# A change to a kernel

A Trainium2 kernel in raw Bass. Each change is traced through the code before it is run; then its result is given, and at the end why.

## The inputs

The reference program's inputs, by name, type and shape:

~~~text
x: float32 [16, 112, 512]
ctx_2048: float32 [16, 375, 512]
mask_BxSxS2_ff0: float32 [16, 112, 375]
L0_xattn_Wq: float32 [512, 512]
L0_xattn_bq: float32 [512]
L0_xattn_Wk: float32 [512, 512]
L0_xattn_bk: float32 [512]
L0_xattn_Wv: float32 [512, 512]
L0_xattn_bv: float32 [512]
L0_ffn_w_up_q: int32 [2048, 512]
L0_ffn_w_up_scale: float32 [2048, 8]
L0_ffn_b_up: float32 [2048]
L0_ffn_w_up_lora_a: float32 [512, 16]
L0_ffn_w_up_lora_b: float32 [16, 2048]
L0_ffn_w_down_q: int32 [512, 2048]
L0_ffn_w_down_scale: float32 [512, 32]
L0_ffn_b_down: float32 [512]
L0_ffn_w_down_lora_a: float32 [2048, 16]
L0_ffn_w_down_lora_b: float32 [16, 512]
~~~

## The kernel

This version passes the check below. Parts that the changes do not touch are left out, as marked.

~~~python
from contextlib import ExitStack
import concourse.bass as bass
from concourse import mybir
ALU = mybir.AluOpType
ACT = mybir.ActivationFunctionType
F32 = mybir.dt.float32
F32R = mybir.dt.float32r
I32 = mybir.dt.int32
P = 128
B, S, E = 16, 112, 512
CTX = 263
KEYS = S + CTX
KPAD = KEYS + 1
VROWS = 3 * P - S
H, R = 2048, 16
KT_E = E // P
GB = 4
GS = GB * S
GROUPS = B // GB
HT = H // P
CHUNK = 512
TILES = B * S // P
CT = CHUNK // P
FULL = TILES // CT
REST = TILES - FULL * CT
EPS = 1e-5
SCALE = float(E) ** -0.5
ZERO_POINT = 7.5
EARLY = 2
PASSES = ((0, 0), (0, 1), (1, 0))
def build(nc, x, mask, ctx_k, ctx_v, w_qkv, b_qk, b_v, up_q, up_s, b_up, down_q, down_s, b_down,
          lora, y_mid, y_mid_rows, out):
    with ExitStack() as ctx:
        base = nc.sbuf_base
        class Map:
            def __init__(self, at):
                self.at = at
            def sb(self, name, shape, dt):
                size = 4
                for n in shape[1:]:
                    size *= n
                t = nc.alloc_sbuf_tensor_at(name, shape, dt, offset=self.at)
                self.at += (size + 31) // 32 * 32
                return t
        base = (base + 31) // 32 * 32
        m = Map(base)
        ident = m.sb("ident", [P, P], F32)
# ... lines 48 to 70 left out
        xT = [m.sb(f"xT{h}", [P, KT_E, GS], F32R) for h in range(2)]
# ... lines 72 to 76 left out
        wv_split = [m.sb(f"wv_split{h}", [P, KT_E, E], F32R) for h in range(2)]
# ... lines 78 to 91 left out
        m = Map(phase_at)
        q_int = m.sb("q_int", [P, 2, 2, E], I32)
        w_real = m.sb("w_real", [P, 2, 2, E], F32)
        up_w = [[m.sb(f"up_w{n}_{h}", [P, KT_E, P], F32R) for h in range(2)] for n in range(EARLY)]
        down_w = [[m.sb(f"down_w{n}_{h}", [P, E], F32R) for h in range(2)] for n in range(EARLY)]
        assert m.at <= rows_at
        m = Map(rows_at)
# ... lines 99 to 101 left out
        assert m.at <= rest_at - 4 * GB * E
        y_in = Map(rest_at - 4 * GB * E).sb("y_in", [P, CT, E], F32)
        m = Map(rest_at)
        hid_high.append(m.sb("hid_high1", [P, CHUNK], F32R))
        hid_low = [m.sb(f"hid_low{n}", [P, CHUNK], F32R) for n in range(2)]
        hidT = [hid_high, hid_low]
        for n in range(EARLY, HT):
            up_w.append([m.sb(f"up_w{n}_{h}", [P, KT_E, P], F32R) for h in range(2)])
            down_w.append([m.sb(f"down_w{n}_{h}", [P, E], F32R) for h in range(2)])
        assert m.at <= nc.sbuf_usable_end, m.at
        ps = ctx.enter_context(nc.psum_tensor("ps", [P, 8, 512], F32))
        QK, LN_T, V_NEW, SCORES, P_T, AV = 0, 2, 3, 4, 5, 6
        LORA_UP, LORA_DOWN, HID, ACC = 0, 1, 3, (5, 6, 7, 2)
        Z_FIRST, Z_LATER = (7, 2), (0, 1)
        def sem(name):
            return ctx.enter_context(nc.semaphore(name))
        s_x = [sem(f"s_x{n}") for n in range(GB)]
        s_xres = [sem(f"s_xres{n}") for n in range(2)]
        s_kctx = [sem(f"s_kctx{n}") for n in range(GB)]
        s_vctx = [sem(f"s_vctx{n}") for n in range(2)]
        s_mask = [sem(f"s_mask{n}") for n in range(2)]
        s_wk = [sem(f"s_wk{n}") for n in range(KT_E)]
        s_w = {n: sem(f"s_w{n}") for n in (0, 2)}
# ... lines 125 to 128 left out
        s_res = [sem(f"s_res{n}") for n in range(CT)]
        s_q = [sem(f"s_q{n}") for n in range(2)]
        s_out = [sem(f"s_out{n}") for n in range(CT)]
        xt_t = sem("xt_t")
        kproj = sem("kproj")
        qproj = sem("qproj")
        vproj = sem("vproj")
        scored = sem("scored")
        p_t = sem("p_t")
        av_done = sem("av_done")
        z_t = sem("z_t")
        lora_up_done = sem("lora_up_done")
        lora_down_done = sem("lora_down_done")
        up_done = sem("up_done")
        down_done = sem("down_done")
# ... lines 144 to 157 left out
        hid_real = sem("hid_real")
        hid_hi = sem("hid_hi")
        wk_lo = sem("wk_lo")
        w_lo = sem("w_lo")
        lora_lo = sem("lora_lo")
        bq_ready = sem("bq_ready")
# ... lines 164 to 168 left out
        k_lo = sem("k_lo")
        v_evac = sem("v_evac")
        v_lo = sem("v_lo")
        maxed = sem("maxed")
        soft = sem("soft")
        inv = sem("inv")
        p_lo = sem("p_lo")
        y_done = sem("y_done")
        z_lo = sem("z_lo")
        up_step = sem("up_step")
        down_step = sem("down_step")
        up_real = sem("up_real")
        down_real = sem("down_real")
        up_lo = sem("up_lo")
        down_lo = sem("down_lo")
        hid_lo = sem("hid_lo")
        out_done = sem("out_done")
        const_step = sem("const_step")
        const_ready = sem("const_ready")
        pads = sem("pads")
        lora_zero = sem("lora_zero")
        root = sem("root")
        res_ready = sem("res_ready")
        block = ctx.enter_context(nc.Block())
        LAST = GROUPS - 1
        def groups(eng, body):
            body(0, True, False)
            with eng.Fori(1, LAST) as g:
                body(g, False, False)
            body(LAST, False, True)
        def chunks(eng, body):
            body(0, CT, CT, True)
            with eng.Fori(1, FULL - 1) as c:
                body(c, CT, CT, False)
            body(FULL - 1, CT, REST, False)
            body(FULL, REST, 0, False)
        UP_A, UP_B, DOWN_A, DOWN_B = 0, E, E + H, E + 2 * H
        @block.sync
        def _(sp):
            def load_x(b, slot):
                sp.dma_start(x_in[0:S, slot, :], x[b]).then_inc(s_x[slot], 16)
            def load_mask(b, slot):
                sp.dma_start(mask_sb[0:S, slot, 0:KEYS], mask[b]).then_inc(s_mask[slot], 16)
            def load_k(b, i):
                sp.dma_start(k_raw[:, i, :, S:KEYS], ctx_k[b]).then_inc(s_kctx[i], 16)
            def load_v(b, slot):
                sp.dma_start(v_raw[S:P, slot, 0, :], ctx_v[b, 0:P - S, :]).then_inc(s_vctx[slot], 16)
                sp.dma_start(v_raw[:, slot, 1:3, :],
                             ctx_v[b, P - S:VROWS, :].rearrange("(t p) e -> p t e", p=P)).then_inc(s_vctx[slot], 16)
            def load_res(b, slot):
                sp.dma_start(x_res[0:S, slot, :], x[b]).then_inc(s_xres[slot], 16)
# ... lines 220 to 245 left out
            def group(g, first, last):
# ... lines 247 to 256 left out
                for i in range(GB):
# ... lines 258 to 268 left out
                    if not (first and i == 0) and not (last and i > 0):
                        sp.wait_ge(k_lo, b)
                        load_k(b + GB - 1, (i - 1) % GB)
                    if last and i < EARLY:
                        if i == 0:
                            sp.wait_ge(qproj, GROUPS * KT_E)
                        load_w(i)
            def load_y(t, slot):
                sp.dma_start(y_in[:, slot, :], y_mid_rows[bass.ts(t, P), :]).then_inc(s_y[slot], 16)
            def load_w(n):
                k = n % 2
                sp.dma_start(q_int[:, k, 0, :], up_q[n]).then_inc(s_q[k], 16)
                sp.dma_start(q_int[:, k, 1, :], down_q[n]).then_inc(s_q[k], 16)
                for half in range(2):
                    rows = slice(half * (P // 2), (half + 1) * (P // 2))
                    sp.dma_start(w_real[rows, k, 0, :], up_s[half, n].partition_broadcast(P // 2)).then_inc(s_q[k], 16)
                    sp.dma_start(w_real[rows, k, 1, :], down_s[half, n].partition_broadcast(P // 2)).then_inc(s_q[k], 16)
            groups(sp, group)
            def next_rows(c, following):
                for j in range(following):
                    sp.wait_ge(z_t, c * CT + j + 1)
                    load_y(c * CT + CT + j, j)
            for n in range(EARLY, HT):
                if n == 4:
                    for k in range(2):
                        sp.wait_ge(s_ymid[k], 16 * (B // 2))
                    next_rows(0, CT)
                sp.wait_ge(up_lo, n - 1)
                sp.wait_ge(down_lo, n - 1)
                load_w(n)
            def chunk(c, tiles, following, first):
                if first:
                    sp.wait_ge(lora_up_done, HT)
                    sp.wait_ge(lora_down_done, HT)
                else:
                    next_rows(c, following)
                for j in range(tiles):
                    if not first:
                        sp.wait_ge(s_out[j], 16 * c)
                    sp.dma_start(y_res[:, j, :], y_mid_rows[bass.ts(c * CT + j, P), :]).then_inc(s_res[j], 16)
# ... lines 309 to 312 left out
        def _(pool):
            pool.memset(ident[:], 0.0).then_inc(const_step, 1)
            pool.memset(minus_half[:], -0.5).then_inc(const_step, 1)
            pool.wait_ge(const_step, 2)
            pool.affine_select(out=ident[:], in_=ident[:], compare_op=ALU.not_equal, fill=1.0, base=0,
                               pattern=[[-1, P]], channel_multiplier=1).then_inc(const_ready, 1)
            pool.memset(lora_raw[:], 0.0).then_inc(lora_zero, 1)
            pool.memset(k_raw[:, :, :, KEYS:KPAD], 0.0).then_inc(pads, 1)
            pool.memset(probs[:, :, KEYS:3 * P], 0.0).then_inc(pads, 1)
            def inv_root(n, slot, rows):
                pool.wait_ge(stats, n + 1)
                pool.tensor_tensor(rstd[0:rows, slot, :], var_eps[0:rows, slot, :], minus_half[0:rows, :],
                                   ALU.pow).then_inc(root, 1)
            for b in range(GB):
                inv_root(b, b % 2, S)
            def store_mid(b, slot):
                pool.wait_ge(y_done, b + 1)
                pool.dma_start(y_mid[b], y_out[0:S, slot, :]).then_inc(s_ymid[slot], 16)
            def group(g, first, last):
                if not first:
                    store_mid(g * GB - 2, 0)
                for i in range(GB):
                    if i == 2 and not first:
                        store_mid(g * GB - 1, 1)
                    inv_root(g * GB + GB + i, i % 2, P if last else S)
                for i in range(GB - 2):
                    store_mid(g * GB + i, i % 2)
            groups(pool, group)
            store_mid(B - 2, 0)
            store_mid(B - 1, 1)
            def chunk(c, tiles, following, first):
                for j in range(following):
                    inv_root(c * CT + (B + CT + j), j % 2, P)
                for j in range(tiles):
                    pool.wait_ge(s_res[j], 16 * c + 16)
                    pool.tensor_tensor(y_res[:, j, :], y_res[:, j, :], bdown_row[:], ALU.add).then_inc(res_ready, 1)
                for j in range(tiles):
                    pool.wait_ge(out_done, c * CT + j + 1)
                    pool.dma_start(out[bass.ts(c * CT + j, P), :], y_res[:, j, :]).then_inc(s_out[j], 16)
            chunks(pool, chunk)
        @block.scalar
        def _(act):
            def w_high(which):
                act.wait_ge(s_w[which], 16)
                high = wv_split[0][:] if which == 2 else qk_split[0][:, which, :, :]
                act.activation(high.rearrange("p k f -> p (k f)"), w_stage[:, which, :],
                               ACT.Copy, scale=SCALE if which == 0 else 1.0).then_inc(w_hi, 1)
            def xt_evacuate(b, i):
                act.wait_ge(xt_t, b + 1)
                act.activation(xT_next[:, :, i * S:(i + 1) * S],
                               ps[:, LN_T, 0:KT_E * S].rearrange("p (k s) -> p k s", k=KT_E),
                               ACT.Copy).then_inc(xt_evac, 1)
            def v_high(b, half_b, slot):
                act.wait_ge(v_evac, b + 1)
                act.wait_ge(s_vctx[slot], half_b * 32 + 32)
                act.wait_ge(av_done, b)
                act.activation(v_split[0][:], v_raw[:, slot, :, :], ACT.Copy).then_inc(v_hi, 1)
            def v_high_first():
                act.wait_ge(v_evac, 1)
                act.wait_ge(s_vctx[0], 32)
                act.activation(v_split[0][:], v_raw[:, 0, :, :], ACT.Copy).then_inc(v_hi, 1)
            def p_high(b, first):
                act.wait_ge(p_t, b + 1)
                if not first:
                    act.wait_ge(av_done, b)
                act.activation(pT[0][:].rearrange("p t s -> p (t s)"), ps[:, P_T, 0:3 * S],
                               ACT.Copy).then_inc(p_hi, 1)
            def k_high(g, i, first):
                b = g * GB + i
                act.wait_ge(k_evac, g * KT_E + KT_E)
                act.wait_ge(s_kctx[i], 16 * g + 16)
                if first and i == 0:
                    act.wait_ge(pads, 2)
                else:
                    act.wait_ge(scored, b)
                act.activation(kT[0][:], k_raw[:, i, :, :], ACT.Copy).then_inc(k_hi, 1)
# ... lines 389 to 393 left out
            def group(g, first, last):
                for k in range(KT_E):
                    if first and k == 0:
                        act.wait_ge(xt_evac, GB)
                    elif k == 0:
                        act.wait_ge(xt_evac, g * GB + GB)
                        act.wait_ge(vproj, g * GB)
                    act.activation(xT[0][:, k, :], xT_next[:, k, :], ACT.Copy).then_inc(xt_hi, 1)
                if not first:
                    v_high(g * GB - 1, g * 2 - 1, 1)
                    p_high(g * GB - 1, False)
                for f in range(KT_E):
                    if first and f < 2:
                        w_high(2 * f)
                    elif first:
                        if f == 2:
                            act.wait_ge(s_lora_in, 64)
                            act.wait_ge(wk_lo, KT_E)
                            act.wait_ge(w_lo, 2)
                        cols = slice((f - 2) * (E + H), (f - 1) * (E + H))
                        act.activation(lora_w[:, cols], lora_raw[:, cols], ACT.Copy).then_inc(lora_hi, 1)
# ... lines 415 to 425 left out
                for f in range(KT_E):
                    act.wait_ge(qproj, g * KT_E + f + 1)
                    act.activation(qT[0][:, f, :], ps[:, QK + f % 2, 0:GS], ACT.Identity,
                                   bias=bq_scaled[:, f:f + 1]).then_inc(q_hi, 1)
                    if not last:
# ... lines 431 to 433 left out
                for i in range(GB):
                    b = g * GB + i
                    if i == 1 and first:
                        v_high_first()
                        p_high(0, True)
                    elif i > 0:
                        v_high(b - 1, g * 2 + (i - 1) // 2, (i - 1) % 2)
                        p_high(b - 1, False)
                    if i < GB - 1:
                        k_high(g, i + 1, first)
# ... lines 444 to 447 left out
                    act.activation(probs[0:S, i % 2, 0:KEYS], logits[0:S, i % 2, 0:KEYS], ACT.Exp,
                                   bias=minus_max[0:S, i % 2, :],
                                   accum_out=row_sum[0:S, i % 2, :]).then_inc(exp_done, 1)
                    if last and 1 <= i <= EARLY:
                        up_high(i - 1)
                        down_high(i - 1)
            def z_high(t, j, banks):
                act.wait_ge(z_t, t + 1)
                act.activation(zT[0][:, :, j * P:(j + 1) * P],
                               ps[:, banks[j % 2], :].rearrange("p (k s) -> p k s", k=KT_E),
                               ACT.Copy).then_inc(z_hi, 1)
            def hidden(c, n, width, first):
                act.wait_ge(up_done, c * HT + n + 1)
                if not (first and n == 0):
                    act.wait_ge(hid_lo, c * HT + n)
                act.activation(hid_raw[:, 0:width], ps[:, HID + n % 2, 0:width], ACT.Relu,
                               bias=bup_col[:, n:n + 1]).then_inc(hid_real, 1)
                if not (first and n < 2):
                    act.wait_ge(down_done, c * HT + n - 1)
                act.activation(hidT[0][n % 2][:, 0:width], ps[:, HID + n % 2, 0:width], ACT.Relu,
                               bias=bup_col[:, n:n + 1]).then_inc(hid_hi, 1)
            def up_high(n):
                act.wait_ge(up_real, n + 1)
                act.activation(up_w[n][0][:].rearrange("p k h -> p (k h)"), w_real[:, n % 2, 0, :],
                               ACT.Copy).then_inc(up_hi, 1)
            def down_high(n):
                act.wait_ge(down_real, n + 1)
                act.activation(down_w[n][0][:], w_real[:, n % 2, 1, :], ACT.Copy).then_inc(down_hi, 1)
            groups(act, group)
            for j in range(2):
                z_high(j, j, Z_FIRST)
            p_high(B - 1, False)
            for j in range(2, CT):
                z_high(j, j, Z_FIRST)
            v_high(B - 1, B // 2 - 1, 1)
            def chunk(c, tiles, following, first):
                for n in range(HT):
                    if first and n + EARLY < HT:
                        if n == 1:
                            act.wait_ge(y_done, B)
                            for k in range(2):
                                act.wait_ge(s_ymid[k], 16 * (B // 2))
                        up_high(n + EARLY)
                    hidden(c, n, tiles * P, first)
                    if first and n + EARLY < HT:
                        down_high(n + EARLY)
                for j in range(following):
                    if j == 0:
                        act.wait_ge(up_done, c * HT + HT)
                    z_high(c * CT + CT + j, j, Z_LATER)
            chunks(act, chunk)
        @block.vector
        def _(dve):
            def ln_stats(n, src, slot, rows):
                dve.bn_stats(bn_raw[0:rows, slot, :], src).then_inc(stats_step, 1)
                dve.wait_ge(stats_step, 2 * n + 1)
                dve.memset(gate[:], 0.0)
                dve.bn_aggr(mean_var[0:rows, slot, :], bn_raw[0:rows, slot, :]).then_inc(stats_step, 1)
                dve.wait_ge(stats_step, 2 * n + 2)
                dve.tensor_scalar(var_eps[0:rows, slot, :], mean_var[0:rows, slot, 1:2], EPS, None,
                                  ALU.add).then_inc(stats, 1)
            def ln_apply(n, dst, src, slot, rows):
                dve.wait_ge(root, n + 1)
                dve.tensor_scalar(dst, src, mean_var[0:rows, slot, 0:1], rstd[0:rows, slot, :],
                                  ALU.subtract, ALU.mult).then_inc(norm, 1)
            def x_stats(g, i):
                dve.wait_ge(s_x[i], g * 16 + 16)
                ln_stats(g * GB + i, x_in[0:S, i, :], i % 2, S)
            def x_apply(b, i, fresh):
                if not fresh:
                    dve.wait_ge(xt_t, b - 1)
                ln_apply(b, x_norm[0:S, i % 2, :], x_in[0:S, i, :], i % 2, S)
            def w_low(which, n):
                dve.wait_ge(w_hi, n + 1)
                hi, lo = ((wv_split[h][:] if which == 2 else qk_split[h][:, which, :, :]).rearrange("p k f -> p (k f)")
                          for h in range(2))
                hi = hi.bitcast(F32)
                dve.scalar_tensor_tensor(lo, w_stage[:, which, :], SCALE if which == 0 else 1.0, hi,
                                         ALU.mult, ALU.subtract).then_inc(w_lo, 1)
            for b in range(0, GB, 2):
                x_stats(0, b)
# ... lines 529 to 531 left out
            for k in range(KT_E):
                dve.wait_ge(wk_hi, k + 1)
                dve.tensor_tensor(qk_split[1][:, 1, k, :], w_stage[:, 1, k * E:(k + 1) * E],
                                  qk_split[0][:, 1, k, :].bitcast(F32), ALU.subtract).then_inc(wk_lo, 1)
            def v_evacuate(b, slot, fresh):
                dve.wait_ge(vproj, b + 1)
                if not fresh:
                    dve.wait_ge(v_lo, b - 1)
                dve.tensor_tensor(v_raw[0:S, slot, 0, :], ps[0:S, V_NEW, :], bv_row[0:S, :],
                                  ALU.add).then_inc(v_evac, 1)
            def v_low(b, slot):
                dve.wait_ge(v_hi, b + 1)
                dve.tensor_tensor(v_split[1][:], v_raw[:, slot, :, :], v_split[0][:].bitcast(F32),
                                  ALU.subtract).then_inc(v_lo, 1)
            def p_low(b):
                dve.wait_ge(p_hi, b + 1)
                dve.tensor_tensor(pT[1][:].rearrange("p t s -> p (t s)"), ps[:, P_T, 0:3 * S],
                                  pT[0][:].rearrange("p t s -> p (t s)").bitcast(F32),
                                  ALU.subtract).then_inc(p_lo, 1)
            def k_low(b, i):
                dve.wait_ge(k_hi, b + 1)
                dve.tensor_tensor(kT[1][:], k_raw[:, i, :, :], kT[0][:].bitcast(F32),
                                  ALU.subtract).then_inc(k_lo, 1)
            def softmax_shift(b, half_b, slot, fresh):
                dve.wait_ge(scored, b + 1)
                dve.wait_ge(s_mask[slot], half_b * 16 + 16)
                if not fresh:
                    dve.wait_ge(exp_done, b - 1)
                dve.memset(gate[:], 0.0)
                dve.tensor_tensor_reduce(logits[0:S, slot, 0:KEYS], ps[0:S, SCORES, 0:KEYS],
                                         mask_sb[0:S, slot, 0:KEYS], 1.0, -3.0e38, ALU.add, ALU.max,
                                         row_max[0:S, slot, :]).then_inc(maxed, 1)
                dve.wait_ge(maxed, b + 1)
                dve.tensor_scalar(minus_max[0:S, slot, :], row_max[0:S, slot, :], -1.0, None,
                                  ALU.mult).then_inc(soft, 1)
            def attended(b, half_b, slot, fresh):
                dve.wait_ge(exp_done, b + 1)
                dve.reciprocal(inv_sum[0:S, slot, :], row_sum[0:S, slot, :]).then_inc(inv, 1)
                dve.wait_ge(inv, b + 1)
                dve.wait_ge(av_done, b + 1)
                dve.wait_ge(s_xres[slot], half_b * 16 + 16)
                if not fresh:
                    dve.wait_ge(s_ymid[slot], half_b * 16)
                dve.scalar_tensor_tensor(y_out[0:S, slot, :], ps[0:S, AV, :], inv_sum[0:S, slot, :],
                                         x_res[0:S, slot, :], ALU.mult, ALU.add).then_inc(y_done, 1)
            def lora_low(half):
                dve.wait_ge(lora_hi, half + 1)
                a, b, na, nb = ((UP_A, UP_B, E, H), (DOWN_A, DOWN_B, H, E))[half]
                for at, rows, n in ((a, slice(64, 128), na), (b, slice(32, 64), nb), (b, slice(96, 128), nb)):
                    part = lora_w[rows, at:at + n]
                    low = dve.tensor_tensor(part, lora_raw[rows, at:at + n], part.bitcast(F32), ALU.subtract)
                low.then_inc(lora_lo, 1)
            def rows_stats(g, i, last):
                if last:
                    y_stats(i, 16, i % 2, i)
                else:
                    x_stats(g + 1, i)
            def rows_apply(g, i, last):
                if last:
                    y_apply(i, i % 2, i)
                else:
                    x_apply(g * GB + GB + i, i, False)
            def group(g, first, last):
                for k in range(KT_E):
                    dve.wait_ge(xt_hi, g * KT_E + k + 1)
                    dve.tensor_tensor(xT[1][:, k, :], xT_next[:, k, :], xT[0][:, k, :].bitcast(F32),
                                      ALU.subtract).then_inc(xt_lo, 1)
                if first:
                    w_low(0, 0)
                    w_low(2, 1)
                    dve.wait_ge(s_bias, 64)
                    dve.tensor_scalar(bq_scaled[:], bqk_col[:, 0:KT_E], SCALE, None, ALU.mult).then_inc(bq_ready, 1)
                else:
                    attended(g * GB - 2, g * 2 - 1, 0, False)
                    v_low(g * GB - 1, 1)
                    p_low(g * GB - 1)
# ... lines 608 to 611 left out
                if first:
                    lora_low(0)
                else:
                    attended(g * GB - 1, g * 2 - 1, 1, False)
                k_low(g * GB, 0)
                rows_stats(g, 2, last)
                rows_stats(g, 3, last)
                for f in range(KT_E):
                    dve.wait_ge(q_hi, g * KT_E + f + 1)
                    dve.scalar_tensor_tensor(qT[1][:, f, :], ps[:, QK + f % 2, 0:GS], bq_scaled[:, f:f + 1],
                                             qT[0][:, f, :].bitcast(F32), ALU.add, ALU.subtract).then_inc(q_lo, 1)
                    if f < 2:
                        rows_apply(g, 2 + f, last)
                if first:
                    lora_low(1)
                for i in range(GB):
                    b = g * GB + i
                    if i > 0:
                        v_low(b - 1, (i - 1) % 2)
                        p_low(b - 1)
                    softmax_shift(b, g * 2 + i // 2, i % 2, first and i < 2)
                    if i < GB - 1:
                        k_low(b + 1, i + 1)
                    v_evacuate(b, i % 2, first and i < 2)
                    if 0 < i < GB - 1:
                        attended(b - 1, g * 2, i - 1, first)
                    if last and 1 <= i <= EARLY:
                        prepare(i - 1)
            def y_stats(t, c16, slot, j):
                dve.wait_ge(s_y[j], c16)
                ln_stats(t + B, y_in[:, j, :], slot, P)
            def y_apply(t, slot, j):
                ln_apply(t + B, y_in[:, j, :], y_in[:, j, :], slot, P)
            def z_low(t, j, banks):
                dve.wait_ge(z_hi, t + 1)
                dve.tensor_tensor(zT[1][:, :, j * P:(j + 1) * P],
                                  ps[:, banks[j % 2], :].rearrange("p (k s) -> p k s", k=KT_E),
                                  zT[0][:, :, j * P:(j + 1) * P].bitcast(F32), ALU.subtract).then_inc(z_lo, 1)
            def prepare(n):
                k = n % 2
                dve.wait_ge(s_q[k], 96 * (n // 2) + 96)
                for part, bank, step, real, product in ((0, LORA_UP, up_step, up_real, lora_up_done),
                                                        (1, LORA_DOWN, down_step, down_real, lora_down_done)):
                    w = w_real[:, k, part, :]
                    dve.scalar_tensor_tensor(w, q_int[:, k, part, :], -ZERO_POINT, w,
                                             ALU.add, ALU.mult).then_inc(step, 1)
                    dve.wait_ge(step, n + 1)
                    dve.wait_ge(product, n + 1)
                    dve.tensor_tensor(w, ps[:, bank, :], w, ALU.add).then_inc(real, 1)
                dve.wait_ge(up_hi, n + 1)
                dve.tensor_tensor(up_w[n][1][:].rearrange("p k h -> p (k h)"), w_real[:, k, 0, :],
                                  up_w[n][0][:].rearrange("p k h -> p (k h)").bitcast(F32),
                                  ALU.subtract).then_inc(up_lo, 1)
                dve.wait_ge(down_hi, n + 1)
                dve.tensor_tensor(down_w[n][1][:], w_real[:, k, 1, :], down_w[n][0][:].bitcast(F32),
                                  ALU.subtract).then_inc(down_lo, 1)
            groups(dve, group)
            for j in range(2):
                z_low(j, j, Z_FIRST)
            attended(B - 2, B // 2 - 1, 0, False)
            p_low(B - 1)
            for j in range(2, CT):
                z_low(j, j, Z_FIRST)
            v_low(B - 1, 1)
            def chunk(c, tiles, following, first):
                for n in range(HT):
                    if first and n + EARLY < HT:
                        prepare(n + EARLY)
                    if first and n == 0:
                        attended(B - 1, B // 2 - 1, 1, False)
                    if n % 2 == 0 and n >= HT // 2 and (n - HT // 2) // 2 < following:
                        j = (n - HT // 2) // 2
                        y_stats(c * CT + (CT + j), 16 * c + 32, j % 2, j)
                    dve.wait_ge(hid_hi, c * HT + n + 1)
                    if not (first and n < 2):
                        dve.wait_ge(down_done, c * HT + n - 1)
                    dve.tensor_tensor(hidT[1][n % 2][:, 0:tiles * P], hid_raw[:, 0:tiles * P],
                                      hidT[0][n % 2][:, 0:tiles * P].bitcast(F32), ALU.subtract).then_inc(hid_lo, 1)
                    if n % 2 == 0 and n >= HT // 2 and (n - HT // 2) // 2 < following:
                        j = (n - HT // 2) // 2
                        y_apply(c * CT + (CT + j), j % 2, j)
                for j in range(following):
                    z_low(c * CT + (CT + j), j, Z_LATER)
                for j in range(tiles):
                    dve.wait_ge(down_done, c * HT + HT)
                    dve.wait_ge(res_ready, c * CT + j + 1)
                    dve.tensor_tensor(y_res[:, j, :], ps[:, ACC[j], :], y_res[:, j, :], ALU.add).then_inc(out_done, 1)
            chunks(dve, chunk)
        @block.tensor
        def _(pe):
            def product(dst, lhs, rhs, steps, done=None):
                n = len(PASSES) * steps
                for s in range(steps):
                    for a, b in PASSES:
                        i = s * len(PASSES) + PASSES.index((a, b))
                        last = pe.matmul(dst, lhs(a, s), rhs(b, s), start=(i == 0), stop=(i == n - 1))
                if done is not None:
                    last.then_inc(done, 1)
            def x_transpose(b, slot, fresh):
                pe.wait_ge(norm, b + 1)
                if not fresh:
                    pe.wait_ge(xt_evac, b)
                for k in range(KT_E):
                    last = pe.transpose(ps[:, LN_T, k * S:(k + 1) * S], x_norm[0:S, slot, k * P:(k + 1) * P],
                                        ident[0:S, 0:S])
                last.then_inc(xt_t, 1)
            def p_transpose(b, slot, fresh):
                pe.wait_ge(exp_done, b + 1)
                if fresh:
                    pe.wait_ge(pads, 2)
                else:
                    pe.wait_ge(p_lo, b)
                for t in range(3):
                    last = pe.transpose(ps[:, P_T, t * S:(t + 1) * S], probs[0:S, slot, t * P:(t + 1) * P],
                                        ident[0:S, 0:S])
                last.then_inc(p_t, 1)
            def attend(b, fresh):
                pe.wait_ge(p_lo, b + 1)
                pe.wait_ge(v_lo, b + 1)
                if not fresh:
                    pe.wait_ge(y_done, b)
                product(ps[0:S, AV, :], lambda h, t: pT[h][:, t, :], lambda h, t: v_split[h][:, t, :], 3, av_done)
            pe.wait_ge(const_ready, 1)
            for b in range(GB):
                x_transpose(b, b % 2, b == 0)
            def group(g, first, last):
                for which, done in ((1, kproj), (0, qproj)):
                    if first and which == 0:
                        pe.wait_ge(w_lo, 1)
                    for f in range(KT_E):
                        if which == 1 and f < 2 and not first:
                            pe.wait_ge(q_lo, g * KT_E - 1 + f)
# ... lines 744 to 749 left out
                        for k in range(KT_E):
# ... lines 751 to 754 left out
                            for a, b in PASSES:
                                mm = pe.matmul(ps[:, QK + f % 2, 0:GS],
                                               qk_split[a][:, which, k, f * P:(f + 1) * P], xT[b][:, k, :],
                                               start=(k == 0 and (a, b) == PASSES[0]),
                                               stop=(k == KT_E - 1 and (a, b) == PASSES[-1]))
                        mm.then_inc(done, 1)
                        if which == 0 and not last:
                            x_transpose(g * GB + GB + f, f % 2, False)
                    if which == 1 and not first:
                        attend(g * GB - 1, False)
                for i in range(GB):
                    b = g * GB + i
                    pe.wait_ge(k_lo, b + 1)
                    pe.wait_ge(q_lo, g * KT_E + KT_E)
                    if not (first and i == 0):
                        pe.wait_ge(maxed, b)
                    product(ps[0:S, SCORES, 0:KPAD], lambda h, k: qT[h][:, k, i * S:(i + 1) * S],
                            lambda h, k: kT[h][:, k, :], KT_E, scored)
                    if first and i == 0:
                        pe.wait_ge(w_lo, 2)
                    else:
                        pe.wait_ge(v_evac, b)
                    product(ps[0:S, V_NEW, :], lambda h, k: xT[h][:, k, i * S:(i + 1) * S],
                            lambda h, k: wv_split[h][:, k, :], KT_E, vproj)
                    if last and i == GB - 1:
                        for j in range(2):
                            z_transpose(j, j, True, Z_FIRST)
                    if i > 0:
                        attend(b - 1, first and i == 1)
                    p_transpose(b, i % 2, first and i == 0)
                    if last and 1 <= i <= EARLY:
                        lora_products(i - 1)
            def z_transpose(t, j, fresh, banks):
                pe.wait_ge(norm, t + B + 1)
                if not fresh:
                    pe.wait_ge(z_lo, t - 1)
                for k in range(KT_E):
                    last = pe.transpose(ps[:, banks[j % 2], k * P:(k + 1) * P], y_in[:, j, k * P:(k + 1) * P], ident[:])
                last.then_inc(z_t, 1)
            def lora_products(n):
                pe.wait_ge(q_lo, GROUPS * KT_E)
                if n > 0:
                    pe.wait_ge(up_real, n)
                for k in range(KT_E):
                    last = pe.matmul(ps[:, LORA_UP, k * P:(k + 1) * P], lora_w[:, UP_A + k * P:UP_A + (k + 1) * P],
                                     lora_w[:, UP_B + n * P:UP_B + (n + 1) * P], start=True, stop=True)
                last.then_inc(lora_up_done, 1)
                if n > 0:
                    pe.wait_ge(down_real, n)
                pe.matmul(ps[:, LORA_DOWN, :], lora_w[:, DOWN_A + n * P:DOWN_A + (n + 1) * P],
                          lora_w[:, DOWN_B:DOWN_B + E], start=True, stop=True).then_inc(lora_down_done, 1)
            def up(c, n, width, first):
                if first:
                    pe.wait_ge(up_lo, n + 1)
                if not (first and n < 2):
                    pe.wait_ge(hid_hi, c * HT + n - 1)
                product(ps[:, HID + n % 2, 0:width], lambda h, k: up_w[n][h][:, k, :],
                        lambda h, k: zT[h][:, k, 0:width], KT_E, up_done)
            def down(c, n, tiles, first):
                if first:
                    pe.wait_ge(down_lo, n + 1)
                pe.wait_ge(hid_lo, c * HT + n + 1)
                for j in range(tiles):
                    if n == 0 and not first:
                        pe.wait_ge(out_done, (c - 1) * CT + j + 1)
                    for a, b in PASSES:
                        mm = pe.matmul(ps[:, ACC[j], :], hidT[a][n % 2][:, j * P:(j + 1) * P], down_w[n][b][:],
                                       start=(n == 0 and (a, b) == PASSES[0]),
                                       stop=(n == HT - 1 and (a, b) == PASSES[-1]))
                mm.then_inc(down_done, 1)
            groups(pe, group)
            for j in range(2, CT):
                z_transpose(j, j, False, Z_FIRST)
            def chunk(c, tiles, following, first):
                for n in range(HT):
                    if first and n + EARLY < HT:
                        lora_products(n + EARLY)
                    if n == 0:
                        pe.wait_ge(z_lo, c * CT + tiles)
                    if first and n == 0:
                        pe.wait_ge(v_evac, B)
                    if first and n == 1:
                        pe.wait_ge(maxed, B)
                    up(c, n, tiles * P, first)
                    if first and n == 0:
                        attend(B - 1, False)
                    if first and n == 1:
                        pe.wait_ge(y_done, B)
                    if n > 0:
                        down(c, n - 1, tiles, first)
                if first:
                    pe.wait_ge(up_real, HT)
                    pe.wait_ge(down_real, HT)
                for j in range(min(2, following)):
                    z_transpose(c * CT + (CT + j), j, False, Z_LATER)
                down(c, HT - 1, tiles, first)
                for j in range(2, following):
                    z_transpose(c * CT + (CT + j), j, False, Z_LATER)
            chunks(pe, chunk)
def kernel(x, ctx_2048, mask_BxSxS2_ff0, L0_xattn_Wq, L0_xattn_bq, L0_xattn_Wk, L0_xattn_bk, L0_xattn_Wv,
           L0_xattn_bv, L0_ffn_w_up_q, L0_ffn_w_up_scale, L0_ffn_b_up, L0_ffn_w_up_lora_a, L0_ffn_w_up_lora_b,
           L0_ffn_w_down_q, L0_ffn_w_down_scale, L0_ffn_b_down, L0_ffn_w_down_lora_a, L0_ffn_w_down_lora_b):
    import concourse.bacc as bacc
    import numpy as np
    from concourse.bass_utils import run_bass_kernel_spmd
    x, ctx, mask = (np.asarray(a) for a in (x, ctx_2048, mask_BxSxS2_ff0))
    tail = ctx[:, :CTX]
    mask = np.concatenate([mask[:, :, CTX:], mask[:, :, :CTX]], axis=2)
    ctx_k = tail.reshape(B, CTX, KT_E, P).transpose(0, 3, 2, 1)
    ctx_v = np.zeros((B, VROWS, E), ctx.dtype)
    ctx_v[:, :CTX] = tail
    w_qkv = np.stack([np.asarray(w).reshape(E, KT_E, P).transpose(2, 1, 0).reshape(P, KT_E * E)
                      for w in (L0_xattn_Wq, L0_xattn_Wk, L0_xattn_Wv)])
    b_qk = np.concatenate([np.asarray(b).reshape(KT_E, P).T for b in (L0_xattn_bq, L0_xattn_bk)], axis=1)
    per = P // 64
    up_q = np.asarray(L0_ffn_w_up_q).reshape(HT, P, KT_E, P).transpose(0, 3, 2, 1).reshape(HT, P, E)
    up_s = np.asarray(L0_ffn_w_up_scale).reshape(HT, P, KT_E, per).transpose(3, 0, 2, 1).reshape(per, HT, E)
    down_q = np.asarray(L0_ffn_w_down_q).reshape(E, HT, P).transpose(1, 2, 0)
    down_s = np.asarray(L0_ffn_w_down_scale).reshape(E, HT, per).transpose(2, 1, 0)
    lora = np.concatenate([np.asarray(L0_ffn_w_up_lora_a).T, np.asarray(L0_ffn_w_up_lora_b),
                           np.asarray(L0_ffn_w_down_lora_a).T, np.asarray(L0_ffn_w_down_lora_b)], axis=1)
    arrays = {
        "x": x, "mask": mask, "ctx_k": ctx_k, "ctx_v": ctx_v, "w_qkv": w_qkv, "b_qk": b_qk,
        "b_v": np.asarray(L0_xattn_bv), "up_q": up_q, "up_s": up_s,
        "b_up": np.asarray(L0_ffn_b_up).reshape(HT, P).T, "down_q": down_q, "down_s": down_s,
        "b_down": np.asarray(L0_ffn_b_down), "lora": lora,
    }
    arrays = {f"in_{name}": np.ascontiguousarray(a) for name, a in arrays.items()}
    nc = bacc.Bacc("TRN2", target_bir_lowering=False, num_devices=1)
    args = {name[3:]: nc.dram_tensor(name, a.shape, mybir.dt.from_np(a.dtype), kind="ExternalInput").ap()
            for name, a in arrays.items()}
    y_mid = nc.dram_tensor("y_mid", (B, S, E), F32, kind="Internal").ap()
    out = nc.dram_tensor("out_0", (B * S, E), F32, kind="ExternalOutput").ap()
    build(nc, y_mid=y_mid, y_mid_rows=y_mid.rearrange("b s e -> (b s) e"), out=out, **args)
    result = run_bass_kernel_spmd(nc, [arrays], core_ids=[0])
    return result.results[0]["out_0"].reshape(B, S, E)
~~~

## The check

Each version is built for the chip and then run in the instruction-level simulator with its race detector on. The run must end, and the outputs must be finite and agree with the reference within bounds. A version can fail by a data race, a semaphore race, a deadlock, NaN or inf, wrong values, a read of memory that it has not written, or a refusal by the build. The simulator fills memory that was never written with NaN and refuses most reads of bytes that still belong to an earlier tile. The race detector takes semaphore waits and drains, with what follows from them, as order. Queue order serves between TensorE's matmuls and transposes, except in the row-tile case below; on another engine it does not order a compute instruction's write after an earlier compute instruction's read, whatever the distance. It also counts as data races, when nothing orders them, two engines on one PSUM bank and 32-partition quadrant, reads included; two matmuls from different row tiles of one tiling mode into one bank and quadrant; and two Pool instructions in which different Q7 cores both read or both write the same 16 partitions, the cores being counted from each operand's start partition. A wait on an engine's compute instruction covers its earlier compute instructions. Most reads of SBUF or PSUM bytes last written under another tensor's name are refused, padding included.

## Change 1, to the kernel above

~~~diff
--- before.py
+++ after.py
@@ -112,7 +112,7 @@
         ps = ctx.enter_context(nc.psum_tensor("ps", [P, 8, 512], F32))
         QK, LN_T, V_NEW, SCORES, P_T, AV = 0, 2, 3, 4, 5, 6
         LORA_UP, LORA_DOWN, HID, ACC = 0, 1, 3, (5, 6, 7, 2)
-        Z_FIRST, Z_LATER = (7, 2), (0, 1)
+        Z_FIRST, Z_LATER = (7, 2, 7, 2), (0, 1, HID, 1)
         def sem(name):
             return ctx.enter_context(nc.semaphore(name))
         s_x = [sem(f"s_x{n}") for n in range(GB)]
@@ -289,7 +289,7 @@
                     sp.wait_ge(z_t, c * CT + j + 1)
                     load_y(c * CT + CT + j, j)
             for n in range(EARLY, HT):
-                if n == 4:
+                if n == 6:
                     for k in range(2):
                         sp.wait_ge(s_ymid[k], 16 * (B // 2))
                     next_rows(0, CT)
@@ -319,6 +319,12 @@
             pool.memset(lora_raw[:], 0.0).then_inc(lora_zero, 1)
             pool.memset(k_raw[:, :, :, KEYS:KPAD], 0.0).then_inc(pads, 1)
             pool.memset(probs[:, :, KEYS:3 * P], 0.0).then_inc(pads, 1)
+            def dequantise(n):
+                k = n % 2
+                pool.wait_ge(s_q[k], 96 * (n // 2) + 96)
+                for part, step in ((0, up_step), (1, down_step)):
+                    pool.scalar_tensor_tensor(w_real[:, k, part, :], q_int[:, k, part, :], -ZERO_POINT,
+                                              w_real[:, k, part, :], ALU.add, ALU.mult).then_inc(step, 1)
             def inv_root(n, slot, rows):
                 pool.wait_ge(stats, n + 1)
                 pool.tensor_tensor(rstd[0:rows, slot, :], var_eps[0:rows, slot, :], minus_half[0:rows, :],
@@ -335,12 +341,20 @@
                     if i == 2 and not first:
                         store_mid(g * GB - 1, 1)
                     inv_root(g * GB + GB + i, i % 2, P if last else S)
-                for i in range(GB - 2):
-                    store_mid(g * GB + i, i % 2)
+                if last:
+                    dequantise(0)
+                store_mid(g * GB, 0)
+                if last:
+                    dequantise(1)
+                store_mid(g * GB + 1, 1)
             groups(pool, group)
             store_mid(B - 2, 0)
+            dequantise(EARLY)
             store_mid(B - 1, 1)
             def chunk(c, tiles, following, first):
+                if first:
+                    for n in range(EARLY + 1, HT):
+                        dequantise(n)
                 for j in range(following):
                     inv_root(c * CT + (B + CT + j), j % 2, P)
                 for j in range(tiles):
@@ -454,7 +468,7 @@
             def z_high(t, j, banks):
                 act.wait_ge(z_t, t + 1)
                 act.activation(zT[0][:, :, j * P:(j + 1) * P],
-                               ps[:, banks[j % 2], :].rearrange("p (k s) -> p k s", k=KT_E),
+                               ps[:, banks[j], :].rearrange("p (k s) -> p k s", k=KT_E),
                                ACT.Copy).then_inc(z_hi, 1)
             def hidden(c, n, width, first):
                 act.wait_ge(up_done, c * HT + n + 1)
@@ -624,6 +638,7 @@
                         rows_apply(g, 2 + f, last)
                 if first:
                     lora_low(1)
+                v_evacuate(g * GB, 0, first)
                 for i in range(GB):
                     b = g * GB + i
                     if i > 0:
@@ -632,11 +647,13 @@
                     softmax_shift(b, g * 2 + i // 2, i % 2, first and i < 2)
                     if i < GB - 1:
                         k_low(b + 1, i + 1)
-                    v_evacuate(b, i % 2, first and i < 2)
+                        v_evacuate(b + 1, (i + 1) % 2, first and i == 0)
                     if 0 < i < GB - 1:
                         attended(b - 1, g * 2, i - 1, first)
+                    if last and i > 1:
+                        weights_low(i - 2)
                     if last and 1 <= i <= EARLY:
-                        prepare(i - 1)
+                        add_products(i - 1)
             def y_stats(t, c16, slot, j):
                 dve.wait_ge(s_y[j], c16)
                 ln_stats(t + B, y_in[:, j, :], slot, P)
@@ -645,19 +662,18 @@
             def z_low(t, j, banks):
                 dve.wait_ge(z_hi, t + 1)
                 dve.tensor_tensor(zT[1][:, :, j * P:(j + 1) * P],
-                                  ps[:, banks[j % 2], :].rearrange("p (k s) -> p k s", k=KT_E),
+                                  ps[:, banks[j], :].rearrange("p (k s) -> p k s", k=KT_E),
                                   zT[0][:, :, j * P:(j + 1) * P].bitcast(F32), ALU.subtract).then_inc(z_lo, 1)
-            def prepare(n):
+            def add_products(n):
                 k = n % 2
-                dve.wait_ge(s_q[k], 96 * (n // 2) + 96)
                 for part, bank, step, real, product in ((0, LORA_UP, up_step, up_real, lora_up_done),
                                                         (1, LORA_DOWN, down_step, down_real, lora_down_done)):
-                    w = w_real[:, k, part, :]
-                    dve.scalar_tensor_tensor(w, q_int[:, k, part, :], -ZERO_POINT, w,
-                                             ALU.add, ALU.mult).then_inc(step, 1)
                     dve.wait_ge(step, n + 1)
                     dve.wait_ge(product, n + 1)
-                    dve.tensor_tensor(w, ps[:, bank, :], w, ALU.add).then_inc(real, 1)
+                    dve.tensor_tensor(w_real[:, k, part, :], ps[:, bank, :], w_real[:, k, part, :],
+                                      ALU.add).then_inc(real, 1)
+            def weights_low(n):
+                k = n % 2
                 dve.wait_ge(up_hi, n + 1)
                 dve.tensor_tensor(up_w[n][1][:].rearrange("p k h -> p (k h)"), w_real[:, k, 0, :],
                                   up_w[n][0][:].rearrange("p k h -> p (k h)").bitcast(F32),
@@ -676,7 +692,8 @@
             def chunk(c, tiles, following, first):
                 for n in range(HT):
                     if first and n + EARLY < HT:
-                        prepare(n + EARLY)
+                        add_products(n + EARLY)
+                        weights_low(n + EARLY)
                     if first and n == 0:
                         attended(B - 1, B // 2 - 1, 1, False)
                     if n % 2 == 0 and n >= HT // 2 and (n - HT // 2) // 2 < following:
@@ -731,6 +748,13 @@
                 if not fresh:
                     pe.wait_ge(y_done, b)
                 product(ps[0:S, AV, :], lambda h, t: pT[h][:, t, :], lambda h, t: v_split[h][:, t, :], 3, av_done)
+            def v_new(g, i, first):
+                if first and i == 0:
+                    pe.wait_ge(w_lo, 2)
+                else:
+                    pe.wait_ge(v_evac, g * GB + i)
+                product(ps[0:S, V_NEW, :], lambda h, k: xT[h][:, k, i * S:(i + 1) * S],
+                        lambda h, k: wv_split[h][:, k, :], KT_E, vproj)
             pe.wait_ge(const_ready, 1)
             for b in range(GB):
                 x_transpose(b, b % 2, b == 0)
@@ -762,6 +786,7 @@
                             x_transpose(g * GB + GB + f, f % 2, False)
                     if which == 1 and not first:
                         attend(g * GB - 1, False)
+                v_new(g, 0, first)
                 for i in range(GB):
                     b = g * GB + i
                     pe.wait_ge(k_lo, b + 1)
@@ -770,12 +795,8 @@
                         pe.wait_ge(maxed, b)
                     product(ps[0:S, SCORES, 0:KPAD], lambda h, k: qT[h][:, k, i * S:(i + 1) * S],
                             lambda h, k: kT[h][:, k, :], KT_E, scored)
-                    if first and i == 0:
-                        pe.wait_ge(w_lo, 2)
-                    else:
-                        pe.wait_ge(v_evac, b)
-                    product(ps[0:S, V_NEW, :], lambda h, k: xT[h][:, k, i * S:(i + 1) * S],
-                            lambda h, k: wv_split[h][:, k, :], KT_E, vproj)
+                    if i < GB - 1:
+                        v_new(g, i + 1, first)
                     if last and i == GB - 1:
                         for j in range(2):
                             z_transpose(j, j, True, Z_FIRST)
@@ -789,7 +810,7 @@
                 if not fresh:
                     pe.wait_ge(z_lo, t - 1)
                 for k in range(KT_E):
-                    last = pe.transpose(ps[:, banks[j % 2], k * P:(k + 1) * P], y_in[:, j, k * P:(k + 1) * P], ident[:])
+                    last = pe.transpose(ps[:, banks[j], k * P:(k + 1) * P], y_in[:, j, k * P:(k + 1) * P], ident[:])
                 last.then_inc(z_t, 1)
             def lora_products(n):
                 pe.wait_ge(q_lo, GROUPS * KT_E)
@@ -835,21 +856,25 @@
                         pe.wait_ge(v_evac, B)
                     if first and n == 1:
                         pe.wait_ge(maxed, B)
+                    if n == HT - 1:
+                        if first:
+                            pe.wait_ge(up_real, HT)
+                            pe.wait_ge(down_real, HT)
+                        for j in range(min(2, following)):
+                            z_transpose(c * CT + (CT + j), j, False, Z_LATER)
                     up(c, n, tiles * P, first)
+                    if n == HT - 1 and following > 2:
+                        pe.wait_ge(hid_hi, c * HT + HT - 1)
+                        z_transpose(c * CT + (CT + 2), 2, True, Z_LATER)
                     if first and n == 0:
                         attend(B - 1, False)
                     if first and n == 1:
                         pe.wait_ge(y_done, B)
                     if n > 0:
                         down(c, n - 1, tiles, first)
-                if first:
-                    pe.wait_ge(up_real, HT)
-                    pe.wait_ge(down_real, HT)
-                for j in range(min(2, following)):
-                    z_transpose(c * CT + (CT + j), j, False, Z_LATER)
+                if following > 3:
+                    z_transpose(c * CT + (CT + 3), 3, False, Z_LATER)
                 down(c, HT - 1, tiles, first)
-                for j in range(2, following):
-                    z_transpose(c * CT + (CT + j), j, False, Z_LATER)
             chunks(pe, chunk)
 def kernel(x, ctx_2048, mask_BxSxS2_ff0, L0_xattn_Wq, L0_xattn_bq, L0_xattn_Wk, L0_xattn_bk, L0_xattn_Wv,
            L0_xattn_bv, L0_ffn_w_up_q, L0_ffn_w_up_scale, L0_ffn_b_up, L0_ffn_w_up_lora_a, L0_ffn_w_up_lora_b,
~~~

### Trace

1. The hunks in order.
 - Z_FIRST and Z_LATER become four-entry bank tables: (7,2,7,2) and (0,1,3,1).
 - SP's y reload moves from n == 4 to n == 6.
 - Pool gains `dequantise(n)`: waits on s_q, reads q_int, rewrites w_real, increments up_step and down_step.
 - In Pool's last group, dequantise(0) and (1) go around the stores. dequantise(2) goes between the final stores, and dequantise(3..15) heads the first chunk.
 - ACT's z_high indexes `banks[j]`.
 - DVE's v_evacuate runs one batch ahead.
 - `prepare` splits into add_products and weights_low. z_low indexes `banks[j]`.
 - PE gains v_new, also one batch ahead, and z_transpose indexes `banks[j]`.
 - PE's z transposes for the next chunk move before and after up(15) and before down(15).

2. v_new and bank 3. PE issues v_new(g,0), then in each trip scores(b) and v_new(i+1) behind `pe.wait_ge(v_evac, g * GB + i)`. DVE evacuates b = g*4 before its loop and b+1 inside trip i.
 - In group 0, vproj 1 is followed by v_evac 1, then v_new(1) and v_evac 2 in trip 0.
 - v_evacuate(b+1) wants v_lo ≥ b, which `v_low(b - 1, ...)` at the top of the same trip supplies. In trip 0 of a later group, v_low(g*4-1) ran near the group's start.
 - The slot in v_raw is therefore free, and neither engine waits on something behind itself.
 - ACT's `act.wait_ge(vproj, g * GB)` still covers all four reads of xT. SP's waits in group are left out, so nothing is claimed for them.

3. Bank 3 as z bank for j = 2. up(14) filled bank 3 + 14%2 = 3, and up(15) uses bank 4. Can the transpose overwrite the bank while hidden(14) reads it? `pe.wait_ge(hid_hi, c * HT + HT - 1)` is count 15 in chunk 0, which is the second activation of n = 14, and it covers the first. The next chunk's up(0) writes bank 3 after `pe.wait_ge(z_lo, c * CT + tiles)`, so after z_low(2). Both sides are ordered.

4. The other z banks. In chunk 0, banks 0 and 1 are the LoRA banks, and the moved waits `up_real, HT` and `down_real, HT` precede the transposes. j = 3 reuses bank 1: with t = 7 it waits z_lo ≥ 6, so tiles 0 to 5 are done, and tile 5 was j = 1. zT is overwritten only after ACT's `act.wait_ge(up_done, c * HT + HT)`. down(15) is not needed by z_low(1), since DVE's trip 15 wants only down_done 14. No cycle arises here.

5. w_real ownership. Pool waits `96 * (n // 2) + 96`, and six DMAs of 16 per load match that. DVE's add waits `step, n + 1`, then increments real. ACT's up_high reads after that, and weights_low waits up_hi. load_w(n) waits up_lo and down_lo ≥ n-1, so weights_low(n-2) has finished. All writers of one slot are ordered. Whether Pool accepts a scalar_tensor_tensor with an int32 input, the Trainium skill does not say; its operands lie in SBUF, which Pool may access.

6. Last group on Pool. dequantise(0) follows four inv_roots, whose stats come before DVE's batch loop. store_mid(12) wants y_done 13, from attended(12) in DVE trip 1, ahead of add_products(0). dequantise(1) then feeds add_products(1) in trip 2. weights_low(0) in trip 2 waits for ACT's down_high(0) of trip 1. This progresses.

7. The boundary. Pool does store_mid(14), dequantise(2), store_mid(15). The last wants y_done 16, from `attended(B - 1, ...)` in DVE's chunk trip 0, after weights_low(2). dequantise(2) needs load_w(2), which waits up_lo 1, already given by weights_low(0). SP blocks at n = 6 on s_ymid, which store_mid(15) supplies before dequantise(3). This too progresses.

8. Pool's first chunk. The order is `for n in range(EARLY + 1, HT): dequantise(n)`, then `inv_root(c * CT + (B + CT + j), ...)`. inv_root(20), the first of these, therefore stands behind dequantise(15). Does DVE need root 21 before it can let dequantise(15) run?
 - DVE trip n does add_products(n+2), weights_low(n+2), the optional y_stats, hid_lo, and then y_apply when n is even and n ≥ 8.
 - At n = 8, j = 0 < following = 4, so y_apply(4,0,0) calls ln_apply(20), whose first line is `dve.wait_ge(root, n + 1)`, that is root ≥ 21.
 - Earlier inv_roots are n = 0..15 for x and 16..19 for the first four y tiles, giving root = 20. Nothing else increments root, so it stays at 20 until Pool leaves the loop.

9. How far Pool can go. In DVE trip 8, weights_low(10) has run, so up_lo = down_lo = 11.
 - SP issues load_w(12), which waits for 11, and dequantise(12) can run.
 - load_w(13) waits `up_lo, n - 1` = 12, given by weights_low(11), which is in DVE trip 9.
 - DVE is held at the end of trip 8 by root ≥ 21.
 - dequantise(13) waits s_q[1] ≥ 96*6+96 = 672, while load_w(1,3,5,7,9,11) give 6*96 = 576. Pool stops there.
 
 The ring is: DVE trip 8 waits for inv_root(20); Pool's inv_root(20) sits behind dequantise(13); that waits for SP's load_w(13); that waits for DVE trip 9.

10. Can any engine break the ring? Pool's queue is strict FIFO per the PSUM page of the Trainium skill, and a blocked wait in its stream holds what follows. SP's stream likewise stands at the wait for up_lo 12. In DVE's stream trip 9 comes after the root wait. The condition is static: chunk 0 always has following = CT = 4, and q loads have only two slots. In the version before, DVE did the dequantising itself and Pool reached inv_root(20) directly, so the ring is new.

11. Weighing. The PSUM, v_raw and w_real moves of steps 2 to 7 are closed by their waits. The ring in steps 8 to 10 is met on every schedule, in the first FFN chunk with DVE in trip 8, and no race found precedes it. A small residue remains for the build refusing Pool's new instruction. The forecast is a hang.

Verdict before the run: it deadlocks (chance of passing: 3 in 100).

### Result

The version was refused by the build.

~~~text
ValueError: I-717: Engine Pool is invalid for TensorScalarPtr instruction. Must be DVE. A scalar_tensor_tensor runs only on the Vector engine (DVE), and the compiler refuses the program. Use nc.vector.scalar_tensor_tensor
  line 350, in _: groups(pool, group)
  line 198, in groups: body(LAST, False, True)
  line 345, in group: dequantise(0)
  line 326, in dequantise: pool.scalar_tensor_tensor(w_real[:, k, part, :], q_int[:, k, part, :], -ZERO_POINT,
~~~

## Trying a fix

The message says that scalar_tensor_tensor runs only on the Vector engine. The first call is `dequantise(0)` in Pool's last group; its `pool.scalar_tensor_tensor(...)` computes `(q_int - 7.5) * w_real`. The change moved that instruction unaltered from DVE's `prepare`. To keep dequantising on Pool, it has to be split into an add and a multiply, with a wait or an explicit drain between them. Step 8's ring would follow: `inv_root(20)` stands behind dequantise(15), while DVE trip 8 wants root 21. Pool's first chunk therefore cannot leave all four `inv_root` calls behind the dequantisations. Trip n applies y tile 4 + (n - 8) / 2 and needs dequantise(n + 2), so the four roots belong after dequantise(10), (12), (14) and (15).

~~~diff
--- before.py
+++ after.py
@@ -189,4 +189,5 @@
         lora_zero = sem("lora_zero")
         root = sem("root")
+        q_shift = sem("q_shift")
         res_ready = sem("res_ready")
         block = ctx.enter_context(nc.Block())
@@ -323,7 +324,10 @@
                 k = n % 2
                 pool.wait_ge(s_q[k], 96 * (n // 2) + 96)
+                pool.tensor_scalar(q_int[:, k, :, :].bitcast(F32), q_int[:, k, :, :], -ZERO_POINT, None,
+                                   ALU.add).then_inc(q_shift, 1)
+                pool.wait_ge(q_shift, n + 1)
                 for part, step in ((0, up_step), (1, down_step)):
-                    pool.scalar_tensor_tensor(w_real[:, k, part, :], q_int[:, k, part, :], -ZERO_POINT,
-                                              w_real[:, k, part, :], ALU.add, ALU.mult).then_inc(step, 1)
+                    pool.tensor_tensor(w_real[:, k, part, :], q_int[:, k, part, :].bitcast(F32),
+                                       w_real[:, k, part, :], ALU.mult).then_inc(step, 1)
             def inv_root(n, slot, rows):
                 pool.wait_ge(stats, n + 1)
@@ -353,8 +357,9 @@
             store_mid(B - 1, 1)
             def chunk(c, tiles, following, first):
-                if first:
-                    for n in range(EARLY + 1, HT):
-                        dequantise(n)
                 for j in range(following):
+                    if first:
+                        end = HT // 2 + EARLY + 2 * j + 1
+                        for n in range(EARLY + 1 if j == 0 else end - 2, min(HT, end)):
+                            dequantise(n)
                     inv_root(c * CT + (B + CT + j), j % 2, P)
                 for j in range(tiles):
~~~

The add writes floats over the integers it reads, and `q_shift` orders the multiply after it; q - 7.5 is exact. `load_w(n)` refills the slot only after up_lo and down_lo, hence after both Pool steps. The ranges 3..10, 11..12, 13..14 and 15 give every root before its y_apply and every weight before its trip. Risks are Pool refusing the converting tensor_scalar or the bitcast output, one more semaphore, and a left-out SP wait that relied on the former v_new order. Chance of passing: 73 in 100.

The patched version passed the check.

The run confirms that Pool's split add and multiply build and that this order of dequantisations and roots ends; the patched version was not run on a chip. The patch cures the fault and keeps dequantising on Pool, giving up only the single instruction and the integer codes, which it overwrites. The root reordering was not tested alone. "needs dequantise(n + 2)" fails for n = 14: the last is dequantise(15), used in trip 13.

## Why change 1 failed

The rule that decides the case comes from the build's message: the instruction is legal on one engine alone, and the objection names the engine, neither shapes nor dtypes. Before the change, `prepare` issued the same expression as `dve.scalar_tensor_tensor(w, q_int[:, k, part, :], -ZERO_POINT, w, ...)`, and issue on DVE is what made it legal.

On a chip. The build refuses this version, so no program exists and nothing reaches a chip.

The trace in hindsight. Step 5 went wrong. It reached the deciding place, whether Pool accepts a scalar_tensor_tensor, left it open and noted that the operands lie in SBUF. That settles memory access, not whether the engine has the instruction. Step 11 kept it as "a small residue" and ranked a hang above it, although a refusal by the build comes before any wait.

The printed kernel gave a warning sign: every printed scalar_tensor_tensor was a `dve.` call, while Pool's arithmetic was `tensor_tensor`. That is a warning only.

The ring of steps 8 to 10 recounts correctly: root stands at 20 against 21, s_q[1] at 576 against 672, and `load_w(13)` needs up_lo 12 while DVE has given 11. It was never run, because the build refused the version first. The patched version does not have it: its `end` is 11 for j = 0, so `dequantise(10)` is the last call before `inv_root(20)`.

To carry over. When a change moves an instruction from the Vector engine to Pool, check that Pool has that instruction at all, apart from whether its operands lie in memory Pool can reach. An open question of that kind ranks ahead of any hang, because the build meets it first.
